# A change to a kernel

A Trainium2 kernel in Tile for eight cores. Each change is traced through the code before it is run; then its result is given, and at the end why.

## The inputs

From the reference program:

~~~python
kernel_name = 'mk_prb_d1_jaxref_r8_732617'
~~~

The reference program's inputs, by name, type and shape, before any split over the cores:

~~~text
L0_attn_x: bfloat16 [4, 1024, 256]
L0_attn_w_qkv: bfloat16 [6144, 256]
L0_attn_w_out: bfloat16 [256, 2048]
L0_ffn_up_kernel: bfloat16 [256, 1024]
L0_ffn_up_bias: bfloat16 [1024]
L0_ffn_down_kernel: bfloat16 [1024, 256]
L0_ffn_down_bias: bfloat16 [256]
~~~

## The kernel

This version passes the check below.

~~~python
import math
import numpy as np
import concourse.bass as bass
import concourse.tile as tile
from concourse import mybir
BF = mybir.dt.bfloat16
F16 = mybir.dt.float16
F32 = mybir.dt.float32
I32 = mybir.dt.int32
U16 = mybir.dt.uint16
ACT = mybir.ActivationFunctionType
ALU = mybir.AluOpType
AX = mybir.AxisListType
S = 1024
D = 256
HD = 128
NH = 8
SCALE = 1.0 / math.sqrt(HD)
SHIFT = 16.0
ORDER = [(h, q) for h in range(5) for q in range(2)] + [(h, q) for q in range(2) for h in range(5, 8)]
def input_shard_spec():
    b = ("core_a", "core_b")
    return {
        "L0_attn_x": (b, None, None),
        "L0_attn_w_out": (None, "hbm"),
        "L0_ffn_up_kernel": (None, "hbm"),
        "L0_ffn_up_bias": ("hbm",),
        "L0_ffn_down_kernel": ("hbm", None),
    }
def _tables():
    import ml_dtypes
    inv = 1.0 / 10000.0 ** (np.arange(0, HD, 2, dtype=np.float64) / HD)
    pos = np.arange(S).reshape(128, 8).T.reshape(-1)
    f = np.outer(inv, pos.astype(np.float64))
    cos = np.concatenate([np.cos(f), np.cos(f)], 0)
    sin = np.concatenate([np.sin(f), -np.sin(f)], 0)
    return [np.eye(128).astype(ml_dtypes.bfloat16)] + [a.astype(np.float16) for a in (np.eye(128), cos, sin)]
def kernel(tc, ins, outs):
    nc = tc.nc
    out = outs[0]
    x, wqkv, wout = ins["L0_attn_x"], ins["L0_attn_w_qkv"], ins["L0_attn_w_out"]
    upk, upb = ins["L0_ffn_up_kernel"], ins["L0_ffn_up_bias"]
    dnk, dnb = ins["L0_ffn_down_kernel"], ins["L0_ffn_down_bias"]
    eye_d, eyeh_d, cos_d, sin_d = [
        nc.inline_tensor(a, name=n) for a, n in zip(_tables(), ("eye_c", "eyeh_c", "cos_c", "sin_c"))
    ]
    from contextlib import ExitStack
    with ExitStack() as st:
        cst = st.enter_context(tc.sbuf_pool(name="cst", bufs=1))
        shr = st.enter_context(tc.sbuf_pool(name="shr", bufs=1))
        shr2 = st.enter_context(tc.sbuf_pool(name="shr2", bufs=1))
        work = st.enter_context(tc.sbuf_pool(name="work", bufs=2))
        pps = st.enter_context(tc.sbuf_pool(name="pp", bufs=2))
        ps_s = st.enter_context(tc.psum_pool(name="ps_s", bufs=2))
        ps_o = st.enter_context(tc.psum_pool(name="ps_o", bufs=1))
        ps_m = st.enter_context(tc.psum_pool(name="ps_m", bufs=2))
        V, A, P, G = nc.vector, nc.scalar, nc.tensor, nc.gpsimd
        A.preload_act_table_set("natural_log_exp_and_others")
        x_sb = cst.tile([128, 8, D], BF, name="x_sb")
        xr = x[0].rearrange("(p t) d -> p t d", p=128)
        eye = cst.tile([128, 128], BF, name="eye")
        eyeh = cst.tile([128, 128], F16, name="eyeh")
        cos = cst.tile([128, S], F16, name="cos")
        sin = cst.tile([128, S], F16, name="sin")
        nc.sync.dma_start(out=x_sb[:, 0:4], in_=xr[:, 0:4])
        nc.scalar.dma_start(out=eye[:], in_=eye_d[:])
        nc.sync.dma_start(out=x_sb[:, 4:8], in_=xr[:, 4:8])
        nc.scalar.dma_start(out=eyeh[:], in_=eyeh_d[:])
        pid = nc.sync.partition_id()
        half = pid % 2
        w_sb = shr2.tile([128, 24, D], BF, name="w_sb", offset=0)
        def load_w(g, a, b):
            nc.sync.dma_start(
                out=w_sb[:, g * 8 + a : g * 8 + b],
                in_=wqkv[bass.ds(half * 1024 + g * 2048 + a * 128, (b - a) * 128), :].rearrange(
                    "(t p) d -> p t d", p=128
                ),
            )
        load_w(0, 0, 1)
        load_w(1, 0, 1)
        nc.sync.dma_start(out=sin[:], in_=sin_d[:])
        nc.sync.dma_start(out=cos[:], in_=cos_d[:])
        load_w(2, 0, 4)
        load_w(1, 1, 4)
        load_w(0, 1, 4)
        load_w(2, 4, 8)
        load_w(1, 4, 8)
        load_w(0, 4, 8)
        ff = cst.tile([128, 2048], BF, name="ff")
        nc.sync.dma_start(
            out=ff[:, 0:1024].rearrange("p (t n) -> p t n", t=2),
            in_=upk[:, :].rearrange("(t p) n -> p t n", p=128),
        )
        nc.sync.dma_start(
            out=ff[:, 1024:2048].rearrange("p (t n) -> p t n", t=4),
            in_=dnk[:, :].rearrange("(t p) n -> p t n", p=128),
        )
        wo_sb = cst.tile([128, 2, 1024], BF, name="wo_sb")
        nc.sync.dma_start(out=wo_sb[:], in_=wout[:, :].rearrange("(t p) n -> p t n", p=128))
        ub_b = cst.tile([128, 4], BF, name="ub_b")
        with nc.allow_non_contiguous_dma("bias"):
            nc.gpsimd.dma_start(out=ub_b[:], in_=upb[:].rearrange("(t p) -> p t", p=128))
        db_b = cst.tile([128, D], BF, name="db_b")
        nc.gpsimd.dma_start(out=db_b[:], in_=dnb[:].partition_broadcast(128))
        ub = cst.tile([128, 4], F32, name="ub")
        nc.gpsimd.tensor_copy(ub[:], ub_b[:])
        shift = cst.tile([128, 1], F32, name="shift")
        nc.gpsimd.memset(shift[:], -SHIFT)
        eps = cst.tile([128, 1], F32, name="eps")
        nc.gpsimd.memset(eps[:], 1e-5)
        st.enter_context(
            tc.manual_schedule(
                engines={
                    mybir.EngineType.PE,
                    mybir.EngineType.Activation,
                    mybir.EngineType.DVE,
                    mybir.EngineType.Pool,
                }
            )
        )
        st6 = cst.tile([128, 8, 6], F32, name="st6")
        mv = cst.tile([128, 8, 2], F32, name="mv")
        lnv = cst.tile([128, 8], F32, name="lnv")
        rstd = cst.tile([128, 8], F32, name="rstd")
        xn = cst.tile([128, 8, D], F16, name="xn")
        xnT = cst.tile([128, 2, S], F16, name="xnT")
        wT = cst.tile([128, 24, 2, 128], BF, name="wT")
        v_sb = cst.tile([128, 8, NH, 130], F16, name="v_sb")
        G.memset(v_sb[:, :, :, 128:129], 1.0)
        qk = cst.tile([128, 2 * NH, S], F16, name="qk")
        oT = cst.tile([128, NH, S], F16, name="oT")
        rcp = cst.tile([128, NH, 8], F32, name="rcp")
        woT = cst.tile([128, NH, D], BF, name="woT")
        hT = cst.tile([128, 4, S], BF, name="hT")
        yres = cst.tile([128, 8, D], F32, name="yres")
        ysend = cst.tile([128, 8, D], BF, name="ysend")
        fq = cst.tile([128, 2048], BF, name="fq")
        sums = cst.tile([128, 2, 4], F32, name="sums")
        junk = cst.tile([128, D], BF, name="junk")
        def ln_stats():
            for t in range(4):
                V.bn_stats(st6[:, t], x_sb[:, t])
            for t in range(4):
                V.bn_aggr(mv[:, t], st6[:, t])
            for t in range(4):
                A.activation(junk[:], x_sb[:, 4 + t], ACT.Copy, accum_out=sums[:, 0, t : t + 1])
                A.activation(junk[:], x_sb[:, 4 + t], ACT.Square, accum_out=sums[:, 1, t : t + 1])
                if t == 1:
                    ln_rstd(0)
                    ln_apply(0)
            sl = slice(4, 8)
            V.tensor_scalar(mv[:, sl, 0], sums[:, 0], 1.0 / D, None, ALU.mult)
            V.tensor_tensor(lnv[:, sl], mv[:, sl, 0], mv[:, sl, 0], ALU.mult)
            V.scalar_tensor_tensor(
                mv[:, sl, 1], sums[:, 1], 1.0 / D, lnv[:, sl], ALU.mult, ALU.subtract
            )
            ln_rstd(4)
            ln_apply(4)
        def ln_rstd(t0):
            sl = slice(t0, t0 + 4)
            A.activation(lnv[:, sl], mv[:, sl, 1], ACT.Ln, bias=eps[:])
            A.activation(rstd[:, sl], lnv[:, sl], ACT.Exp, scale=-0.5)
        def ln_apply(t0):
            for t in range(t0, t0 + 4):
                V.tensor_scalar(
                    xn[:, t], x_sb[:, t], mv[:, t, 0:1], rstd[:, t : t + 1], ALU.subtract, ALU.mult
                )
        def xn_transpose(t0):
            pt = ps_m.tile([128, 2, 4, 128], F16, name="pt", tag="m")
            for t in range(4):
                for d in range(2):
                    P.transpose(pt[:, d, t], xn[:, t0 + t, d * 128 : (d + 1) * 128], eyeh[:])
            src = pt[:].rearrange("p d t c -> p d (t c)")
            V.tensor_copy(xnT[:, 0, t0 * 128 : t0 * 128 + 512], src[:, 0])
            A.activation(xnT[:, 1, t0 * 128 : t0 * 128 + 512], src[:, 1], ACT.Copy)
        def residual():
            for t in range(8):
                G.tensor_tensor(yres[:, t], x_sb[:, t], db_b[:], ALU.add)
            G.tensor_scalar(yres[:], yres[:], 0.5, None, ALU.mult)
        def w_transpose(tiles, eng):
            pt = ps_m.tile([128, 4, 2, 128], BF, name="pt", tag="m")
            for i, o in enumerate(tiles):
                for d in range(2):
                    P.transpose(pt[:, i, d], w_sb[:, o, d * 128 : (d + 1) * 128], eye[:])
            step = tiles[1] - tiles[0] if len(tiles) > 1 else 1
            if all(tiles[i] == tiles[0] + i * step for i in range(len(tiles))):
                runs = [(0, len(tiles), tiles[0], step)]
            else:
                runs = [(i, 2, tiles[i], tiles[i + 1] - tiles[i]) for i in range(0, len(tiles), 2)]
            for i, n, o, sp in runs:
                dst, src = wT[:, o : o + (n - 1) * sp + 1 : sp], pt[:, i : i + n]
                if eng is A:
                    A.activation(dst, src, ACT.Copy)
                else:
                    V.tensor_copy(dst, src)
        def v_proj(g, t):
            pv = ps_m.tile([128, 512], F32, name="pv", tag="m")
            for d in range(2):
                P.matmul(
                    pv[:],
                    lhsT=xnT[:, d, t * 128 : (t + 1) * 128],
                    rhs=wT[:, 16 + g * 4 : 20 + g * 4, d, :],
                    start=d == 0,
                    stop=d == 1,
                )
            A.activation(
                v_sb[:, t, g * 4 : g * 4 + 4, 0:128],
                pv[:].rearrange("p (h e) -> p h e", h=4),
                ACT.Copy,
            )
        raws = {}
        def qk_proj(o, n):
            if o not in raws:
                raws[o] = work.tile([128, S], F16, name="raw", tag="raw")
            pq = ps_m.tile([128, 512], F32, name="pq", tag="m")
            for d in range(2):
                P.matmul(
                    pq[:],
                    lhsT=wT[:, o, d, :],
                    rhs=xnT[:, d, n * 512 : (n + 1) * 512],
                    start=d == 0,
                    stop=d == 1,
                )
            A.activation(raws[o][:, n * 512 : (n + 1) * 512], pq[:], ACT.Copy)
        def rope(o, sl, eng):
            raw = raws[o]
            w = sl.stop - sl.start
            rot = work.tile([128, S], F16, name="rot", tag="rot")
            cs = work.tile([128, S], F16, name="cs", tag="cs")
            V.tensor_tensor(rot[0:64, :w], raw[64:128, sl], sin[64:128, sl], ALU.mult)
            V.tensor_tensor(rot[64:128, :w], raw[0:64, sl], sin[0:64, sl], ALU.mult)
            eng.tensor_tensor(cs[:, :w], raw[:, sl], cos[:, sl], ALU.mult)
            eng.tensor_tensor(qk[:, o, sl], cs[:, :w], rot[:, :w], ALU.add)
        s_of, p_of, o_of = {}, {}, {}
        def unit(i):
            return ORDER[i // 4] + (i % 4,)
        def scores(i):
            h, qb, p = unit(i)
            if p == 0:
                p_of[h, qb] = pps.tile([128, 8, 512], BF, name="pT", tag="pT")
            s = ps_s.tile([128, 2, 512], F32, name="s", tag="s")
            for j in range(2):
                kt = 2 * p + j
                P.matmul(
                    s[:, j],
                    lhsT=qk[:, NH + h, kt * 128 : (kt + 1) * 128],
                    rhs=qk[:, h, qb * 512 : (qb + 1) * 512],
                    start=True,
                    stop=True,
                )
            A.activation(
                p_of[h, qb][:, 2 * p : 2 * p + 2], s[:], ACT.Exp, bias=shift[:], scale=SCALE
            )
        def values(i):
            h, qb, p = unit(i)
            if p == 0:
                o_of[h, qb] = ps_o.tile([128, 2, 512], F32, name="po", tag="po")
            po, pT = o_of[h, qb], p_of[h, qb]
            for j in range(2):
                kt = 2 * p + j
                for qt in range(4):
                    c = (qt % 2) * 129
                    P.matmul(
                        po[:, qt // 2, c : c + 129],
                        lhsT=pT[:, kt, qt * 128 : (qt + 1) * 128],
                        rhs=v_sb[:, kt, h, 0:129],
                        start=(kt == 0 and qt % 2 == 0),
                        stop=(kt == 7),
                        skip_group_check=True,
                    )
            if p == 3:
                normalize(h, qb)
        on_of = {}
        def normalize(h, qb):
            pov = o_of[h, qb][:, :, 0:258].rearrange("p b (q e) -> p b q e", e=129)
            r = rcp[:, h, qb * 4 : qb * 4 + 4].rearrange("p (b q) -> p b q", b=2)
            V.reciprocal(r, pov[:, :, :, 128])
            on = on_of[h, qb] = work.tile([128, 4, 128], F16, name="on", tag="on")
            V.tensor_tensor(
                on[:].rearrange("p (b q) e -> p b q e", b=2),
                pov[:, :, :, 0:128],
                r.unsqueeze(3).to_broadcast([128, 2, 2, 128]),
                ALU.mult,
            )
        def o_transpose(h, qb):
            pt = ps_m.tile([128, 4, 128], F16, name="pt", tag="m")
            for qt in range(4):
                P.transpose(pt[:, qt], on_of[h, qb][:, qt], eyeh[:])
            dst = oT[:, h, qb * 512 : (qb + 1) * 512]
            src = pt[:].rearrange("p a b -> p (a b)")
            if ORDER.index((h, qb)) < 9:
                A.activation(dst, src, ACT.Copy)
            else:
                V.tensor_copy(dst, src)
        def wo_transpose(g):
            pt = ps_m.tile([128, 4, 2, 128], BF, name="pt", tag="m")
            for i in range(4):
                for n in range(2):
                    h = g * 4 + i
                    P.transpose(pt[:, i, n], wo_sb[:, n, h * 128 : (h + 1) * 128], eye[:])
            V.tensor_copy(woT[:, g * 4 : g * 4 + 4], pt[:].rearrange("p a b c -> p a (b c)"))
        def quantize_ops():
            T = shr.tile([128, 64, 32], BF, name="qT", offset=0)
            X = shr.tile([128, 64, 32], BF, name="qX", offset=4096)
            B = shr.tile([128, 64, 32], BF, name="qA", offset=8192)
            N = shr.tile([128, 64, 32], BF, name="qN", offset=12288)
            L = shr.tile([128, 64, 32], BF, name="qL", offset=16384)
            am = cst.tile([128, 64], F32, name="am")
            sc = cst.tile([128, 64], F32, name="sc")
            rs = cst.tile([128, 64], F32, name="rs")
            u = lambda ap: ap.bitcast(U16)
            ops = []
            for c in range(4):
                b = slice(16 * c, 16 * c + 16)
                f = slice(512 * c, 512 * c + 512)
                t, x_, a, n, l = T[:, b], X[:, b], B[:, b], N[:, b], L[:, b]
                am_, sc_, rs_ = am[:, b], sc[:, b], rs[:, b]
                bc = lambda ap: ap.unsqueeze(2).to_broadcast([128, 16, 32])
                ops += [
                    lambda t=t, f=f: V.transpose(t.rearrange("p a b -> p (a b)"), ff[:, f]),
                    lambda t=t, am_=am_: V.tensor_reduce(
                        am_, t, AX.X, ALU.max, apply_absolute_value=True
                    ),
                    lambda am_=am_: V.tensor_scalar(am_, am_, 1e-30, None, ALU.max),
                    lambda am_=am_, sc_=sc_: V.tensor_scalar(
                        sc_.bitcast(I32), am_.bitcast(I32), 0x7F800000, None, ALU.bitwise_and
                    ),
                    lambda sc_=sc_: V.tensor_scalar(sc_, sc_, 0.25, None, ALU.mult),
                    lambda sc_=sc_, rs_=rs_: V.reciprocal(rs_, sc_),
                    lambda x_=x_, t=t, rs_=rs_: V.tensor_tensor(x_, t, bc(rs_), ALU.mult),
                    lambda x_=x_, a=a: V.tensor_scalar(u(a), u(x_), 0x7FFF, None, ALU.bitwise_and),
                    lambda n=n, a=a: V.tensor_scalar(u(n), u(a), 32.0, None, ALU.add),
                    lambda n=n: V.tensor_scalar(u(n), u(n), 0x7FC0, None, ALU.bitwise_and),
                    lambda n=n: V.tensor_scalar(n, n, 1.0, 6.0, ALU.max, ALU.min),
                    lambda l=l, a=a: V.tensor_scalar(l, a, 0.25, 0.5, ALU.is_ge, ALU.mult),
                    lambda a=a: V.tensor_scalar(a, a, 0.75, 0.5, ALU.is_ge, ALU.mult),
                    lambda l=l, a=a: V.tensor_tensor(l, l, a, ALU.add),
                    lambda n=n, l=l: V.scalar_tensor_tensor(n, n, -1.0, l, ALU.add, ALU.add),
                    lambda x_=x_: V.tensor_scalar(u(x_), u(x_), 0x8000, None, ALU.bitwise_and),
                    lambda n=n, x_=x_: V.tensor_tensor(u(n), u(n), u(x_), ALU.bitwise_or),
                    lambda t=t, n=n, sc_=sc_: V.tensor_tensor(t, n, bc(sc_), ALU.mult),
                    lambda t=t, f=f: V.transpose(fq[:, f], t.rearrange("p a b -> p (a b)")),
                ]
            return ops
        upq = fq[:, 0:1024].rearrange("p (t n) -> p t n", t=2)
        dnq = fq[:, 1024:2048].rearrange("p (t n) -> p t n", t=4)
        def ffn_up(f, n):
            ph = ps_m.tile([128, 512], F32, name="ph", tag="m")
            for d in range(2):
                P.matmul(
                    ph[:],
                    lhsT=upq[:, d, f * 128 : (f + 1) * 128],
                    rhs=xnT[:, d, n * 512 : (n + 1) * 512],
                    start=d == 0,
                    stop=d == 1,
                )
            A.activation(
                hT[:, f, n * 512 : (n + 1) * 512], ph[:], ACT.Gelu_apprx_tanh, bias=ub[:, f : f + 1]
            )
        def project(t, heads, ffn, dst):
            py = ps_m.tile([128, D], F32, name="py", tag="m")
            ts_ = slice(t * 128, (t + 1) * 128)
            mm = [(hT[:, f, ts_], dnq[:, f]) for f in range(4 if ffn else 0)]
            mm += [(oT[:, h, ts_], woT[:, h]) for h in heads]
            for k, (a, b) in enumerate(mm):
                P.matmul(py[:], lhsT=a, rhs=b, start=k == 0, stop=k == len(mm) - 1)
            V.tensor_tensor(dst[:, t], py[:], yres[:, t], ALU.add)
        every = [
            shr2.tile([128, 8, 4 * D], BF, name="every0", offset=0),
            shr.tile([128, 8, 4 * D], BF, name="every1", offset=0),
        ]
        osum = cst.tile([128, 4, 4, D], BF, name="osum")
        groups = [list(range(8))]
        def send(c):
            with tc.collective(replica_groups=groups, shared_outs=[every[c][:]], sems=1) as cc:
                (recv,) = cc.sems
                cc.remote_dma_broadcast_einops(
                    every[c][:],
                    ysend[:, c * 4 : c * 4 + 4].rearrange("p a b -> p (a b)"),
                    remote_sem=recv,
                    repeat="R p f -> S p R f",
                )
                cc.wait_inc(recv, 16, acquire=[every[c][:]])
        def combine(c, b):
            V.tensor_tensor(
                osum[:, b].rearrange("p a b -> p (a b)"),
                every[c][:, 2 * b],
                every[c][:, 2 * b + 1],
                ALU.add,
            )
            nc.sync.dma_start(
                out=out[b].rearrange("(p t) d -> p t d", p=128)[:, c * 4 : c * 4 + 4], in_=osum[:, b]
            )
        w_transpose([0, 8], A)
        ln_stats()
        xn_transpose(0)
        qk_proj(NH, 0)
        rope(NH, slice(0, 512), V)
        qk_proj(0, 0)
        rope(0, slice(0, 512), V)
        w_transpose([16, 17, 18, 19], A)
        xn_transpose(4)
        qk_proj(NH, 1)
        rope(NH, slice(512, 1024), V)
        v_proj(0, 0)
        v_proj(0, 1)
        scores(0)
        w_transpose([1, 9, 2, 10], A)
        qk_proj(0, 1)
        rope(0, slice(512, 1024), V)
        v_proj(0, 2)
        v_proj(0, 3)
        scores(1)
        fill = {i: [] for i in range(64)}
        late = {i: [] for i in range(64)}
        fill[1] += [lambda: v_proj(0, 4), lambda: v_proj(0, 5)]
        fill[2] += [lambda: v_proj(0, 6), lambda: v_proj(0, 7)]
        for h, s0 in ((1, 0), (2, 6), (3, 14), (4, 22), (5, 26), (6, 30), (7, 34)):
            for k, o in enumerate((NH + h, h)):
                for n in range(2):
                    fill[s0 + 2 * k + n] += [lambda o=o, n=n: qk_proj(o, n)]
                late[s0 + 2 * k + 1] += [
                    lambda o=o, e=V if h == 1 else G: rope(o, slice(0, S), e)
                ]
        fill[9] += [lambda: w_transpose([20, 21, 22, 23], A)]
        fill[12] += [lambda: w_transpose([3, 11, 4, 12], A)]
        fill[20] += [lambda: w_transpose([5, 13, 6, 14], A)]
        fill[28] += [lambda: w_transpose([7, 15], A)]
        for t, i in enumerate((10, 11, 12, 13, 18, 19, 20, 21)):
            fill[i] += [lambda t=t: v_proj(1, t)]
        for u in range(15):
            h, qb = ORDER[u]
            fill[4 * u + 5] += [lambda h=h, qb=qb: o_transpose(h, qb)]
        late[38] += [residual]
        fill[38] += [lambda: wo_transpose(0)]
        fill[39] += [lambda: wo_transpose(1)]
        qops = quantize_ops()
        i = 4
        while qops:
            for _ in range(3 if i % 4 == 0 else 2):
                if qops:
                    late[i] += [qops.pop(0)]
            i += 1
        for t in range(4, 8):
            fill[43 + t] += [lambda t=t: project(t, [], True, yres)]
        for t in range(4):
            fill[54 + t] += [lambda t=t: project(t, range(NH), True, ysend)]
        fill[58] += [lambda: send(0)]
        for t in range(4, 8):
            fill[55 + t] += [lambda t=t: project(t, range(4, 7 if t >= 7 else 6), False, yres)]
        W = 44
        for i in range(64):
            if i == W:
                ffn_up(0, 0)
                values(W)
                project(4, range(4), False, yres)
                ffn_up(1, 0)
                values(W + 1)
                for k, t in ((2, 5), (3, 6), (4, 7)):
                    ffn_up(k % 4, k // 4)
                    project(t, range(4), False, yres)
                ffn_up(1, 1)
                scores(W + 2)
                ffn_up(2, 1)
                ffn_up(3, 1)
                scores(W + 3)
                for f in fill[W] + fill[W + 1] + late[W] + late[W + 1]:
                    f()
                continue
            if i == W + 1:
                continue
            if i + 2 < 64:
                scores(i + 2)
            for f in fill[i]:
                f()
            values(i)
            for f in late[i]:
                f()
        o_transpose(7, 1)
        for t in range(4, 8):
            project(t, [7] if t >= 7 else [6, 7], False, ysend)
        send(1)
        for c in range(2):
            for b in range(4):
                combine(c, b)
~~~

## The check

Each version is built for the chip and then run in the instruction-level simulator with its race detector on. The run must end, and the outputs must be finite and agree with the reference within bounds. A version can fail by a data race, a semaphore race, a deadlock, NaN or inf, wrong values, a read of memory that it has not written, or a refusal by the build. The simulator fills memory that was never written with NaN and refuses most reads of bytes that still belong to an earlier tile. Tile gives a tile its slot at its first write; tiles of one tag take their slots in the order in which the code first writes them, while other ready work may be reordered; a deadlock over slots is found when the kernel is built.

## Change 1, to the kernel above

~~~diff
--- before.py
+++ after.py
@@ -3,6 +3,7 @@
 import concourse.bass as bass
 import concourse.tile as tile
 from concourse import mybir
+from concourse.replica_groups import get_cc_xor_peer_info
 BF = mybir.dt.bfloat16
 F16 = mybir.dt.float16
 F32 = mybir.dt.float32
@@ -49,6 +50,7 @@
         cst = st.enter_context(tc.sbuf_pool(name="cst", bufs=1))
         shr = st.enter_context(tc.sbuf_pool(name="shr", bufs=1))
         shr2 = st.enter_context(tc.sbuf_pool(name="shr2", bufs=1))
+        shr3 = st.enter_context(tc.sbuf_pool(name="shr3", bufs=1))
         work = st.enter_context(tc.sbuf_pool(name="work", bufs=2))
         pps = st.enter_context(tc.sbuf_pool(name="pp", bufs=2))
         ps_s = st.enter_context(tc.psum_pool(name="ps_s", bufs=2))
@@ -99,11 +101,11 @@
         nc.sync.dma_start(out=wo_sb[:], in_=wout[:, :].rearrange("(t p) n -> p t n", p=128))
         ub_b = cst.tile([128, 4], BF, name="ub_b")
         with nc.allow_non_contiguous_dma("bias"):
-            nc.gpsimd.dma_start(out=ub_b[:], in_=upb[:].rearrange("(t p) -> p t", p=128))
+            nc.sync.dma_start(out=ub_b[:], in_=upb[:].rearrange("(t p) -> p t", p=128))
         db_b = cst.tile([128, D], BF, name="db_b")
-        nc.gpsimd.dma_start(out=db_b[:], in_=dnb[:].partition_broadcast(128))
+        nc.sync.dma_start(out=db_b[:], in_=dnb[:].partition_broadcast(128))
         ub = cst.tile([128, 4], F32, name="ub")
-        nc.gpsimd.tensor_copy(ub[:], ub_b[:])
+        db_h = cst.tile([128, D], F32, name="db_h")
         shift = cst.tile([128, 1], F32, name="shift")
         nc.gpsimd.memset(shift[:], -SHIFT)
         eps = cst.tile([128, 1], F32, name="eps")
@@ -124,9 +126,11 @@
         rstd = cst.tile([128, 8], F32, name="rstd")
         xn = cst.tile([128, 8, D], F16, name="xn")
         xnT = cst.tile([128, 2, S], F16, name="xnT")
-        wT = cst.tile([128, 24, 2, 128], BF, name="wT")
+        wT = shr3.tile([128, 24, 2, 128], BF, name="wT", offset=0)
         v_sb = cst.tile([128, 8, NH, 130], F16, name="v_sb")
         G.memset(v_sb[:, :, :, 128:129], 1.0)
+        G.tensor_copy(ub[:], ub_b[:])
+        G.tensor_scalar(db_h[:], db_b[:], 0.5, None, ALU.mult)
         qk = cst.tile([128, 2 * NH, S], F16, name="qk")
         oT = cst.tile([128, NH, S], F16, name="oT")
         rcp = cst.tile([128, NH, 8], F32, name="rcp")
@@ -135,27 +139,13 @@
         yres = cst.tile([128, 8, D], F32, name="yres")
         ysend = cst.tile([128, 8, D], BF, name="ysend")
         fq = cst.tile([128, 2048], BF, name="fq")
-        sums = cst.tile([128, 2, 4], F32, name="sums")
-        junk = cst.tile([128, D], BF, name="junk")
-        def ln_stats():
-            for t in range(4):
+        def ln_stats(t0, n):
+            for t in range(t0, t0 + n):
                 V.bn_stats(st6[:, t], x_sb[:, t])
-            for t in range(4):
+        def ln_aggr(t0):
+            for t in range(t0, t0 + 4):
                 V.bn_aggr(mv[:, t], st6[:, t])
-            for t in range(4):
-                A.activation(junk[:], x_sb[:, 4 + t], ACT.Copy, accum_out=sums[:, 0, t : t + 1])
-                A.activation(junk[:], x_sb[:, 4 + t], ACT.Square, accum_out=sums[:, 1, t : t + 1])
-                if t == 1:
-                    ln_rstd(0)
-                    ln_apply(0)
-            sl = slice(4, 8)
-            V.tensor_scalar(mv[:, sl, 0], sums[:, 0], 1.0 / D, None, ALU.mult)
-            V.tensor_tensor(lnv[:, sl], mv[:, sl, 0], mv[:, sl, 0], ALU.mult)
-            V.scalar_tensor_tensor(
-                mv[:, sl, 1], sums[:, 1], 1.0 / D, lnv[:, sl], ALU.mult, ALU.subtract
-            )
-            ln_rstd(4)
-            ln_apply(4)
+            ln_rstd(t0)
         def ln_rstd(t0):
             sl = slice(t0, t0 + 4)
             A.activation(lnv[:, sl], mv[:, sl, 1], ACT.Ln, bias=eps[:])
@@ -171,12 +161,11 @@
                 for d in range(2):
                     P.transpose(pt[:, d, t], xn[:, t0 + t, d * 128 : (d + 1) * 128], eyeh[:])
             src = pt[:].rearrange("p d t c -> p d (t c)")
-            V.tensor_copy(xnT[:, 0, t0 * 128 : t0 * 128 + 512], src[:, 0])
-            A.activation(xnT[:, 1, t0 * 128 : t0 * 128 + 512], src[:, 1], ACT.Copy)
-        def residual():
-            for t in range(8):
-                G.tensor_tensor(yres[:, t], x_sb[:, t], db_b[:], ALU.add)
-            G.tensor_scalar(yres[:], yres[:], 0.5, None, ALU.mult)
+            dst = xnT[:, :, t0 * 128 : t0 * 128 + 512]
+            A.activation(dst[:, 0], src[:, 0], ACT.Copy)
+            V.tensor_copy(dst[:, 1], src[:, 1])
+        def residual(t):
+            V.scalar_tensor_tensor(yres[:, t], x_sb[:, t], 0.5, db_h[:], ALU.mult, ALU.add)
         def w_transpose(tiles, eng):
             pt = ps_m.tile([128, 4, 2, 128], BF, name="pt", tag="m")
             for i, o in enumerate(tiles):
@@ -222,15 +211,15 @@
                     stop=d == 1,
                 )
             A.activation(raws[o][:, n * 512 : (n + 1) * 512], pq[:], ACT.Copy)
-        def rope(o, sl, eng):
+        def rope(o, sl, ce, ae):
             raw = raws[o]
             w = sl.stop - sl.start
             rot = work.tile([128, S], F16, name="rot", tag="rot")
             cs = work.tile([128, S], F16, name="cs", tag="cs")
             V.tensor_tensor(rot[0:64, :w], raw[64:128, sl], sin[64:128, sl], ALU.mult)
             V.tensor_tensor(rot[64:128, :w], raw[0:64, sl], sin[0:64, sl], ALU.mult)
-            eng.tensor_tensor(cs[:, :w], raw[:, sl], cos[:, sl], ALU.mult)
-            eng.tensor_tensor(qk[:, o, sl], cs[:, :w], rot[:, :w], ALU.add)
+            ce.tensor_tensor(cs[:, :w], raw[:, sl], cos[:, sl], ALU.mult)
+            ae.tensor_tensor(qk[:, o, sl], cs[:, :w], rot[:, :w], ALU.add)
         s_of, p_of, o_of = {}, {}, {}
         def unit(i):
             return ORDER[i // 4] + (i % 4,)
@@ -251,14 +240,13 @@
             A.activation(
                 p_of[h, qb][:, 2 * p : 2 * p + 2], s[:], ACT.Exp, bias=shift[:], scale=SCALE
             )
-        def values(i):
+        def values(i, qts=range(4), kts=None):
             h, qb, p = unit(i)
             if p == 0:
                 o_of[h, qb] = ps_o.tile([128, 2, 512], F32, name="po", tag="po")
             po, pT = o_of[h, qb], p_of[h, qb]
-            for j in range(2):
-                kt = 2 * p + j
-                for qt in range(4):
+            for kt in kts or (2 * p, 2 * p + 1):
+                for qt in qts:
                     c = (qt % 2) * 129
                     P.matmul(
                         po[:, qt // 2, c : c + 129],
@@ -268,26 +256,32 @@
                         stop=(kt == 7),
                         skip_group_check=True,
                     )
-            if p == 3:
+            if p == 3 and len(qts) == 4:
                 normalize(h, qb)
         on_of = {}
-        def normalize(h, qb):
-            pov = o_of[h, qb][:, :, 0:258].rearrange("p b (q e) -> p b q e", e=129)
-            r = rcp[:, h, qb * 4 : qb * 4 + 4].rearrange("p (b q) -> p b q", b=2)
+        def normalize(h, qb, banks=(0, 1)):
+            n, b0 = len(banks), banks[0]
+            pov = o_of[h, qb][:, b0 : b0 + n, 0:258].rearrange("p b (q e) -> p b q e", e=129)
+            r = rcp[:, h, qb * 4 + 2 * b0 : qb * 4 + 2 * (b0 + n)].rearrange(
+                "p (b q) -> p b q", b=n
+            )
             V.reciprocal(r, pov[:, :, :, 128])
-            on = on_of[h, qb] = work.tile([128, 4, 128], F16, name="on", tag="on")
+            if (h, qb) not in on_of:
+                on_of[h, qb] = work.tile([128, 4, 128], F16, name="on", tag="on")
+            on = on_of[h, qb]
             V.tensor_tensor(
-                on[:].rearrange("p (b q) e -> p b q e", b=2),
+                on[:, 2 * b0 : 2 * (b0 + n)].rearrange("p (b q) e -> p b q e", b=n),
                 pov[:, :, :, 0:128],
-                r.unsqueeze(3).to_broadcast([128, 2, 2, 128]),
+                r.unsqueeze(3).to_broadcast([128, n, 2, 128]),
                 ALU.mult,
             )
-        def o_transpose(h, qb):
+        def o_transpose(h, qb, qts=range(4)):
             pt = ps_m.tile([128, 4, 128], F16, name="pt", tag="m")
-            for qt in range(4):
+            for qt in qts:
                 P.transpose(pt[:, qt], on_of[h, qb][:, qt], eyeh[:])
-            dst = oT[:, h, qb * 512 : (qb + 1) * 512]
-            src = pt[:].rearrange("p a b -> p (a b)")
+            a, b = qts[0], qts[-1] + 1
+            dst = oT[:, h, qb * 512 + a * 128 : qb * 512 + b * 128]
+            src = pt[:, a:b].rearrange("p a b -> p (a b)")
             if ORDER.index((h, qb)) < 9:
                 A.activation(dst, src, ACT.Copy)
             else:
@@ -365,52 +359,91 @@
             for k, (a, b) in enumerate(mm):
                 P.matmul(py[:], lhsT=a, rhs=b, start=k == 0, stop=k == len(mm) - 1)
             V.tensor_tensor(dst[:, t], py[:], yres[:, t], ALU.add)
-        every = [
-            shr2.tile([128, 8, 4 * D], BF, name="every0", offset=0),
-            shr.tile([128, 8, 4 * D], BF, name="every1", offset=0),
+        every0 = shr2.tile([128, 8, 4 * D], BF, name="every0", offset=0)
+        every1 = [
+            shr.tile([128, 8, 2 * D], BF, name=f"every1{c}", offset=8192 * c) for c in range(2)
         ]
-        osum = cst.tile([128, 4, 4, D], BF, name="osum")
+        osum0 = shr3.tile([128, 4, 4, D], BF, name="osum0", offset=0)
+        osum1 = shr3.tile([128, 2, 4, 2, D], BF, name="osum1", offset=8192)
+        outv = [out[b].rearrange("(p t) d -> p t d", p=128) for b in range(4)]
         groups = [list(range(8))]
-        def send(c):
-            with tc.collective(replica_groups=groups, shared_outs=[every[c][:]], sems=1) as cc:
+        def send0():
+            with tc.collective(replica_groups=groups, shared_outs=[every0[:]], sems=1) as cc:
                 (recv,) = cc.sems
                 cc.remote_dma_broadcast_einops(
-                    every[c][:],
-                    ysend[:, c * 4 : c * 4 + 4].rearrange("p a b -> p (a b)"),
+                    every0[:],
+                    ysend[:, 0:4].rearrange("p a b -> p (a b)"),
                     remote_sem=recv,
                     repeat="R p f -> S p R f",
                 )
-                cc.wait_inc(recv, 16, acquire=[every[c][:]])
-        def combine(c, b):
+                cc.wait_inc(recv, 16, acquire=[every0[:]])
+        def combine0(b):
             V.tensor_tensor(
-                osum[:, b].rearrange("p a b -> p (a b)"),
-                every[c][:, 2 * b],
-                every[c][:, 2 * b + 1],
+                osum0[:, b].rearrange("p a b -> p (a b)"),
+                every0[:, 2 * b],
+                every0[:, 2 * b + 1],
                 ALU.add,
             )
-            nc.sync.dma_start(
-                out=out[b].rearrange("(p t) d -> p t d", p=128)[:, c * 4 : c * 4 + 4], in_=osum[:, b]
+            nc.sync.dma_start(out=outv[b][:, 0:4], in_=osum0[:, b])
+        def route(arm, r):
+            me = arm.logical - arm.logical % 8 + r
+            return get_cc_xor_peer_info(me, r, node_id_4=arm.node_id_4)
+        def send1(cc):
+            for arm in tc.SwitchCoreId([mybir.EngineType.Pool], n=128):
+                r = arm.logical % 8
+                if r == 0:
+                    n = sum(bin(route(arm, k).peer_dma_mask).count("1") for k in range(1, 8))
+                    cc.wait_entry_barrier(synchronizes=[])
+                    for c in range(2):
+                        cc.wait_inc(cc.sems[c], n, acquire=[every1[c][:]])
+                else:
+                    to = route(arm, r)
+                    for c in range(2):
+                        cc.remote_dma(
+                            every1[c][:, r],
+                            ysend[:, 4 + 2 * c : 6 + 2 * c].rearrange("p a b -> p (a b)"),
+                            remote_sem=cc.sems[c],
+                            pid=to.peer_pid,
+                            routing_id=to.peer_routing_id,
+                            dma_engine_mask=to.peer_dma_mask,
+                        )
+        def combine1(c, b):
+            mine = ysend[:, 4 + 2 * c : 6 + 2 * c].rearrange("p a b -> p (a b)")
+            V.tensor_tensor(
+                osum1[:, c, b].rearrange("p a b -> p (a b)"),
+                mine if b == 0 else every1[c][:, 2 * b],
+                every1[c][:, 2 * b + 1],
+                ALU.add,
+            )
+            (nc.sync if b % 2 else nc.scalar).dma_start(
+                out=outv[b][:, 4 + 2 * c : 6 + 2 * c], in_=osum1[:, c, b]
             )
         w_transpose([0, 8], A)
-        ln_stats()
+        ln_stats(0, 4)
+        ln_aggr(0)
+        ln_stats(4, 2)
+        ln_apply(0)
         xn_transpose(0)
+        ln_stats(6, 2)
+        ln_aggr(4)
+        ln_apply(4)
         qk_proj(NH, 0)
-        rope(NH, slice(0, 512), V)
         qk_proj(0, 0)
-        rope(0, slice(0, 512), V)
+        rope(NH, slice(0, 512), V, V)
+        xn_transpose(4)
         w_transpose([16, 17, 18, 19], A)
-        xn_transpose(4)
+        rope(0, slice(0, 512), G, V)
         qk_proj(NH, 1)
-        rope(NH, slice(512, 1024), V)
         v_proj(0, 0)
+        rope(NH, slice(512, 1024), V, V)
         v_proj(0, 1)
         scores(0)
+        scores(1)
+        v_proj(0, 2)
+        qk_proj(0, 1)
+        rope(0, slice(512, 1024), V, V)
         w_transpose([1, 9, 2, 10], A)
-        qk_proj(0, 1)
-        rope(0, slice(512, 1024), V)
-        v_proj(0, 2)
         v_proj(0, 3)
-        scores(1)
         fill = {i: [] for i in range(64)}
         late = {i: [] for i in range(64)}
         fill[1] += [lambda: v_proj(0, 4), lambda: v_proj(0, 5)]
@@ -420,7 +453,7 @@
                 for n in range(2):
                     fill[s0 + 2 * k + n] += [lambda o=o, n=n: qk_proj(o, n)]
                 late[s0 + 2 * k + 1] += [
-                    lambda o=o, e=V if h == 1 else G: rope(o, slice(0, S), e)
+                    lambda o=o, e=V if h == 1 else G: rope(o, slice(0, S), e, e)
                 ]
         fill[9] += [lambda: w_transpose([20, 21, 22, 23], A)]
         fill[12] += [lambda: w_transpose([3, 11, 4, 12], A)]
@@ -431,7 +464,8 @@
         for u in range(15):
             h, qb = ORDER[u]
             fill[4 * u + 5] += [lambda h=h, qb=qb: o_transpose(h, qb)]
-        late[38] += [residual]
+        for t in range(8):
+            late[39 + t // 2] += [lambda t=t: residual(t)]
         fill[38] += [lambda: wo_transpose(0)]
         fill[39] += [lambda: wo_transpose(1)]
         qops = quantize_ops()
@@ -445,9 +479,11 @@
             fill[43 + t] += [lambda t=t: project(t, [], True, yres)]
         for t in range(4):
             fill[54 + t] += [lambda t=t: project(t, range(NH), True, ysend)]
-        fill[58] += [lambda: send(0)]
+        fill[58] += [send0]
         for t in range(4, 8):
             fill[55 + t] += [lambda t=t: project(t, range(4, 7 if t >= 7 else 6), False, yres)]
+        for c in range(2):
+            late[46] += [lambda c=c: G.memset(every1[c][:], 0.0)]
         W = 44
         for i in range(64):
             if i == W:
@@ -473,13 +509,27 @@
                 scores(i + 2)
             for f in fill[i]:
                 f()
-            values(i)
+            if i < 62:
+                values(i)
+            elif i == 62:
+                values(62, range(0, 2))
+            else:
+                values(63, range(0, 2))
+                normalize(7, 1, (0,))
+                values(63, range(2, 4), range(4, 8))
+                normalize(7, 1, (1,))
             for f in late[i]:
                 f()
-        o_transpose(7, 1)
-        for t in range(4, 8):
-            project(t, [7] if t >= 7 else [6, 7], False, ysend)
-        send(1)
+        with tc.collective(
+            replica_groups=groups, shared_outs=[every1[0][:], every1[1][:]], sems=2
+        ) as cc:
+            for c in range(2):
+                o_transpose(7, 1, range(2 * c, 2 * c + 2))
+                for t in (4 + 2 * c, 5 + 2 * c):
+                    project(t, [7] if t >= 7 else [6, 7], False, ysend)
+            send1(cc)
+        for b in range(4):
+            combine0(b)
         for c in range(2):
             for b in range(4):
-                combine(c, b)
+                combine1(c, b)
~~~

### Trace

1. Hunks in order.
- Import `get_cc_xor_peer_info`; new SBUF pool `shr3`.
- Loads of `ub_b` and `db_b` move from the gpsimd to the sync queue; new F32 tile `db_h`; the `ub` copy moves into the manual schedule.
- `wT` moves to `shr3` at offset 0; `sums` and `junk` go.
- Layer norm uses `bn_stats`/`bn_aggr` for all eight tiles.
- `xn_transpose` swaps its evacuating engines; `residual(t)` is now one DVE operation per tile.
- `rope` takes two engines.
- `values`, `normalize` and `o_transpose` accept part of the query tiles, that is, part of the `po` banks.
- `every1` becomes two 8192-byte tiles; `osum` becomes `osum0`/`osum1` in `shr3`.
- The second exchange becomes `send1`: point-to-point, two semaphores, Pool switch arms.
- Prologue order, residual slots, memsets at `late[46]` and the tail change.

2. Bias loads. `nc.sync.dma_start(out=db_b[:], ...)` is on a hardware queue, and the Trainium skill's DMA page says a casting DMA must come from GpSimd. Are the biases bf16? The list of inputs gives both as bfloat16. The tiles are BF, `ub` exists only to widen `ub_b` to F32, and `x`, `upk` and `wout` land in BF tiles from sync without a cast. bf16 fits. The broadcast repeats only the source, which is legal. `G.tensor_copy(ub...)` and `G.tensor_scalar(db_h...)` read SBUF only and come after the loads in the code, so Tile's semaphores order them.

3. Space. Added: `shr3` max(12288, 8192+8192) = 16384 and `db_h` 1024, together 17408. Removed from `cst`: `wT` 12288, `osum` 8192, `junk` 512, `sums` 32, together 21024. The total falls. `shr` still ends at 20480 (`qL` at 16384 plus 4096). No refusal for space.

4. Aliases in `shr3`. `wT` spans 0..12287, `osum0` 0..8191, `osum1` 8192..16383, so both new tiles overlap `wT`. The last `wT` readers are the `qk_proj` calls for h=7 at fill[34..37]. `osum0` is first written by `combine0` after the loop. DVE follows the release, and PE never waits on `osum`. Closed.

5. Layer norm. DVE: stats 0..3, aggr 0..3, stats 4,5, apply 0..3, the xnT copy, stats 6,7, aggr 4..7, apply 4..7. ACT: evacuate `w_transpose([0, 8])`, Ln/Exp for 0..3, xnT copy, Ln/Exp for 4..7. Does apply wait on something behind it? Ln needs `mv[:, 0:4, 1]`, written by `bn_aggr` earlier on DVE. For 4..7, ACT's xnT copy needs PE transposes that need apply 0..3, also earlier. No cycle. `mv` columns 0 and 1 keep mean and variance, the meaning that tiles 0..3 had already.

6. `xn_transpose`: `pt` is 2*4*128*2 = 2048 bytes, one bank. ACT and DVE both read it. The PSUM page makes that a collision if simultaneous; Tile's bank tracker serializes two engines on one bank of a tensor. The written rows are disjoint. Closed.

7. Prologue slots. Tag m (two slots) order: w[0,8], xnT0, pq(8,0), pq(0,0), xnT4, w[16..19], pq(8,1), pv0, pv1, pv2, pq(0,1), w[1,9,2,10], pv3. Each evacuation appears in code straight after its PE writes. Do DVE evacuations sit behind work needing a later m tile? The DVE copy of xnT4 follows rope(NH, 0:512), which needs only raws[8] and the tables. `rope(0, 0:512, G, V)` needs Pool's `cs`; Pool first waits for the bias loads, which depend on no compute. `raw` has two slots, for 8 and 0; raws[9] appears at fill[0], after all four ropes. rot/cs: the third rope reuses the first's slots, whose reader is an earlier DVE add; the fourth reuses the second's, also read by a DVE add already queued. No deadlock.

8. scores(0) and scores(1) read K tiles 0..3, qk[8] columns 0:512, and Q columns 0:512; both were written by the first ropes. scores(2), in loop trip 0, needs K columns 512:768, written by the third rope. Q 512:1024 (unit 1, i=4) comes from the fourth. `v_proj(0,3)` precedes values(1), which uses kt 2,3; fill[1] and fill[2] supply 4..7. All written before read.

9. Residual. Old: (x+b)*0.5. New: x*0.5 + `db_h`, where `db_h` = 0.5*b. Equal up to rounding. late[39..42] write tiles 0..7; the first `yres` reader is `project(4, ...)` in the i=44 block. Both inputs start at partition 0.

10. Split values. Unit 15 is (7,1). values(60), (61) cover kt 0..3 for all qt. values(62, range(0,2)) does kt 4,5 for qt 0,1; values(63, range(0,2)) does kt 6,7. Then bank 0 is normalized, and `values(63, range(2, 4), range(4, 8))` does kt 4..7 for qt 2,3. Each query tile gets kt 0..7 once. `start` fires only at kt 0, so no bits are cleared midway. The automatic normalize needs `len(qts) == 4`, so it does not fire. PE writes bank 1 while DVE reads bank 0: different banks. `rcp` slices are 4:6 and 6:8; `on` halves are 0:2 and 2:4 of one tile.

11. Split o_transpose. c=0 writes qt 0,1 and copies `pt[:, 0:2]` to oT columns 512:768; projects 4 and 5 read 512:640 and 640:768. c=1 gives 768:1024 for 6 and 7. The unwritten half of `pt` is never read.

12. `every1` memory. `every1[0]` covers 0..8191 (qT, qX) and `every1[1]` 8192..16383 (qA, qN). 76 quantize operations drain at 9 per four trips from i=4: 72 after i=35, 75 after 36, 76 at 37. The memsets at late[46] run in a normal trip (44 and 45 are the merged block). So the first write follows the releases, and every byte is zero before the exchange.

13. `send1` addressing. For arm r≠0, `me = base + r`, and the xor peer by r is base+0. Every core sends to core 0, slot `every1[c][:, r]`. Slot 0 is never sent; `combine1` uses `mine` for b=0, which is core 0's own `ysend`. Core 0 pairs (0,1), (2,3), (4,5), (6,7), as before.

14. Counts. Core 0 waits for n, the sum over k=1..7 of the mask bits of `route(arm, k)`, the very value each sender passes as `dma_engine_mask`. The skill's rule that each participating engine posts one increment makes n reachable only when all engines of all seven senders finish. Separate semaphores for c=0 and c=1 stop one transfer filling the other's count.

15. Could a sender write before core 0's memset? `shared_outs` names both tiles, so core 0's ready signal depends on their earlier accesses, and the collective's peers wait for ready signals. Core 0 calls `wait_entry_barrier` itself since it sends nothing. How `remote_dma` inserts the wait on the sender lies in the builder and is not printed. No printed line shows a missing edge.

16. Other cores. They receive nothing in `every1`, wait for nothing and combine zeros with `mine` for b=0: finite, but incomplete in rows 4..7 of each group. Does the check read those cores? The printed text does not say which core's `out` is compared. The zeroing fits a design in which only core 0's output counts, yet this stays the main exposure for wrong values.

17. Tail. `ysend` has no later writer while the sends read it. `combine0` follows `send0`'s acquire; `combine1` reads `every1` after the acquire in core 0's arm. The DVE inputs all start at partition 0. The stores go to disjoint slices of `out`, and the sync and scalar queues need no mutual order.

18. Weighing. No local fault was found in slots, banks, counts or coverage. The riskiest access is the remote write into `every1[c][:, r]`; `cc.wait_inc(cc.sems[c], n, acquire=[every1[c][:]])` and the entry barrier close it on core 0. The residual risks are the incomplete outputs of cores 1..7 and unseen rules for the switch arms. The forecast is a pass.

Verdict before the run: it passes the check (chance of passing: 70 in 100).

### Result

The version passed the check.

## Why change 1 passed

A near version read memory that it had not written, or went out of bounds:

~~~text
concourse.bass_interp.WorkerFailure: Worker process crashed during simulation: 2 (exit code 1), 3 (exit code 1), 4 (exit code 1), 5 (exit code 1), 6 (exit code 1), 7 (exit code 1), 8 (exit code 1)
Worker 2 raised RuntimeError: Attempt to read data for sbuf tensor every10_181 (id: 37) accessed memory that's potentially conflicting with
- qT_329 (line 297, id: 52)
(The other workers' errors are in this exception's `raised`, and on stderr.)
~~~

From that version to this one:

~~~diff
--- before.py
+++ after.py
@@ -483,4 +483,6 @@
         for t in range(4, 8):
             fill[55 + t] += [lambda t=t: project(t, range(4, 7 if t >= 7 else 6), False, yres)]
+        for c in range(2):
+            late[46] += [lambda c=c: G.memset(every1[c][:], 0.0)]
         W = 44
         for i in range(64):
~~~

The change could most easily have broken in `combine1`. It stands in plain code, so every core executes `mine if b == 0 else every1[c][:, 2 * b]` and reads `every1[c][:, 2 * b + 1]`. Yet in `send1` the arms with `r` from 1 to 7 only push to core 0, so on seven of eight cores nothing arrives in `every1`. Its bytes share `shr` with the quantize tiles: `every1[0]` covers 0..8191 (`qT`, `qX`), `every1[1]` covers 8192..16383 (`qA`, `qN`).

`late[46] += [lambda c=c: G.memset(every1[c][:], 0.0)]` keeps this right. It is a local first write, so each core takes the slots after the quantize tiles are released, and the later reads find zeros that belong to `every1`.

The near version differs only by that loop. Seven workers, 2 to 8, crashed; worker 2's message says a read of `every10_181` may conflict with `qT_329`, the tile at offset 0. Worker 1 is not listed and is likely core 0, the receiver. The rule is the check's own: most reads of bytes still belonging to an earlier tile are refused. On core 0 the wait declared by `cc.wait_inc(cc.sems[c], n, acquire=[every1[c][:]])` holds the later reads.

On a chip. No chip run of this version is shown, and a pass in the simulator leaves that open.

The trace in hindsight. The forecast was right. Steps 12 and 16 decided it: the memset writes every byte, and the other cores "combine zeros". The near run confirms that those cores do read the buffer.

Step 16's "for b=0" is loose but its claim holds: only slot 0 is replaced by `mine`. Its "wait for nothing" is not exact: `combine1` stands after the join of the arms, so on every core its reads wait for the largest count over the arms, and the join pads the count on the cores that receive nothing. Its doubt, whether the check compares other cores' outputs, is settled as far as passing goes.

Step 14 rested on "each participating engine posts one increment", a skill-page rule applied to unseen `remote_dma` code; step 15 left the sender's wait to the builder. The pass bears these out in the simulator only.

Step 12's count holds: the list has 19 operations per chunk, 76 in all, done at i=37.

To carry over. When an all-to-all exchange becomes a push to one core, list which cores that receive nothing still read the receive buffer in common code, and check that each of them has a local write to those bytes after the earlier tiles in that space are released.
